# Cross-attention mask moved from the score matmuls into the row-maximum pass on the vector engine

A Trainium2 kernel in raw Bass, reviewed for correctness before it was run.

## The reference

~~~python
import numpy as np
import jax
import jax.numpy as jnp
def _softmax(x, axis=-1):
    return jax.nn.softmax(x, axis=axis)
def _gelu(x):
    return jax.nn.gelu(x, approximate=True)
def _silu(x):
    return jax.nn.silu(x)
def _sigmoid(x):
    return jax.nn.sigmoid(x)
def _layernorm(x, axis=-1, eps=1e-05):
    m = jnp.mean(x, axis=axis, keepdims=True)
    v = jnp.var(x, axis=axis, keepdims=True)
    return (x - m) / jnp.sqrt(v + eps)
def _scatter_add(tgt, idx, src, axis=0):
    return tgt.at[idx].add(src)
def _segment_sum(src, seg, n):
    return jax.ops.segment_sum(src, seg, n)
kernel_name = 'mk_decoder_preln_d1_seqx_r4_e38185'
def setup_inputs(seed: int=0):
    np.random.seed(seed)
    _w = jnp.asarray
    def _rec_inputs():
        import jax
        import jax.numpy as jnp
        _rk = jax.random.key(seed)
        x = -0.0002928 + 1 * jax.random.normal(jax.random.fold_in(_rk, 1), (32, 256, 256), jnp.float32)
        _lenS = 256 - jax.random.randint(jax.random.fold_in(_rk, 7), (32,), 0, max(1, 256 // 4) + 1, jnp.int32)
        _lenS2 = 256 - jax.random.randint(jax.random.fold_in(_rk, 8), (32,), 0, max(1, 256 // 4) + 1, jnp.int32)
        _ctx_1024P = jax.random.normal(jax.random.fold_in(_rk, 11), (32, 16, 256), jnp.float32)
        _ctx_1024c = jax.random.dirichlet(jax.random.fold_in(_rk, 511), 0.3 * jnp.ones((16,), jnp.float32), (32, 256))
        _ctx_1024t = jnp.einsum('bsk,bkd->bsd', _ctx_1024c, _ctx_1024P)
        _ctx_1024t = _ctx_1024t * jax.lax.rsqrt(jnp.mean(jnp.square(_ctx_1024t)) + 1e-12) * 0.953939
        ctx_1024 = -1.39393e-06 + 0.999914 * (_ctx_1024t + 0.3 * jax.random.normal(jax.random.fold_in(_rk, 611), (32, 256, 256), jnp.float32))
        _validS = jnp.arange(256)[None, :] < _lenS[:, None]
        _validS2 = jnp.arange(256)[None, :] < _lenS2[:, None]
        _causal = jnp.tril(jnp.ones((256, 256), dtype=bool))
        mask_1x1xSxS2_ik0 = jnp.where(jnp.broadcast_to(_validS2[0:1, None, None, :], (1, 1, 256, 256)), 0, 1).astype(jnp.int32)
        return (x, ctx_1024, mask_1x1xSxS2_ik0)
    x, ctx_1024, mask_1x1xSxS2_ik0 = _rec_inputs()
    def _L0_attn_setup():
        import jax, jax.numpy as jnp
        import numpy as np
        B, S, E = (4, 512, 256)
        H, KVH = (16, 4)
        D = E // H
        QL, KVL = (64, 32)
        ROPE_BASE = 10000.0
        def _rope(x):
            d = x.shape[-1]
            inv_freq = 1.0 / ROPE_BASE ** (jnp.arange(0, d, 2, dtype=jnp.float32) / d)
            t = jnp.arange(x.shape[1], dtype=jnp.float32)
            freqs = jnp.outer(t, inv_freq)
            cos = jnp.cos(freqs)[None, :, None, :].astype(x.dtype)
            sin = jnp.sin(freqs)[None, :, None, :].astype(x.dtype)
            x1, x2 = (x[..., ::2], x[..., 1::2])
            r1 = x1 * cos - x2 * sin
            r2 = x1 * sin + x2 * cos
            return jnp.stack([r1, r2], axis=-1).reshape(x.shape)
        key = jax.random.key(seed)
        ks = jax.random.split(key, 7)
        s = 0.02
        return {'x': jax.random.normal(ks[0], (B, S, E), dtype=jnp.float32), 'Wqa': jax.random.normal(ks[1], (E, QL), dtype=jnp.float32) * s, 'Wqb': jax.random.normal(ks[2], (QL, E), dtype=jnp.float32) * s, 'Wkva': jax.random.normal(ks[3], (E, KVL), dtype=jnp.float32) * s, 'Wkvb': jax.random.normal(ks[4], (KVL, KVH * D * 2), dtype=jnp.float32) * s, 'Wout': jax.random.normal(ks[5], (E, E), dtype=jnp.float32) * s, 'bout': jax.random.normal(ks[6], (E,), dtype=jnp.float32) * s}
    _L0_attn_all = _L0_attn_setup()
    _L0_attn_in = {k: v for k, v in _L0_attn_all.items() if k in ('Wqa', 'Wqb', 'Wkva', 'Wkvb', 'Wout', 'bout')}
    del _L0_attn_all
    def _L0_xattn_setup():
        import jax, jax.numpy as jnp
        import numpy as np
        import math
        B, S, D, H = (2, 512, 256, 16)
        DK = D // H
        def _split_heads(x):
            b, s, _ = x.shape
            return x.reshape(b, s, H, DK).transpose(0, 2, 1, 3)
        key = jax.random.key(seed)
        ks = jax.random.split(key, 12)
        std = 1.0 / math.sqrt(D)
        inp = {'q': jax.random.normal(ks[0], (B, S, D), jnp.float32), 'k': jax.random.normal(ks[1], (B, S, D), jnp.float32), 'v': jax.random.normal(ks[2], (B, S, D), jnp.float32), 'mask': jnp.tril(jnp.ones((S, S), jnp.int32))[None, None, :, :], 'wq': jax.random.normal(ks[3], (D, D), jnp.float32) * std, 'bq': jax.random.normal(ks[4], (D,), jnp.float32) * std, 'wk': jax.random.normal(ks[5], (D, D), jnp.float32) * std, 'bk': jax.random.normal(ks[6], (D,), jnp.float32) * std, 'wv': jax.random.normal(ks[7], (D, D), jnp.float32) * std, 'bv': jax.random.normal(ks[8], (D,), jnp.float32) * std, 'wo': jax.random.normal(ks[9], (D, D), jnp.float32) * std, 'bo': jax.random.normal(ks[10], (D,), jnp.float32) * std}
        return inp
    _L0_xattn_all = _L0_xattn_setup()
    _L0_xattn_in = {k: v for k, v in _L0_xattn_all.items() if k in ('wq', 'bq', 'wk', 'bk', 'wv', 'bv', 'wo', 'bo')}
    del _L0_xattn_all
    def _L0_ffn_setup():
        import jax, jax.numpy as jnp
        import numpy as np
        EXP_W, MAN_W = (4, 3)
        EXP_MAC, MAN_MAC = (5, 10)
        B, S, D = (8, 512, 256)
        H = 4 * D
        def float_quantize(x, exp, man):
            bias = 2 ** (exp - 1) - 1
            min_exp = 1 - bias
            max_val = (2.0 - 2.0 ** (-man)) * 2.0 ** bias
            ax = jnp.abs(x)
            e = jnp.floor(jnp.log2(jnp.where(ax > 0, ax, 1.0)))
            e = jnp.maximum(e, float(min_exp))
            scale = jnp.exp2(e - man)
            q = jnp.round(x / scale) * scale
            q = jnp.where(jnp.abs(q) > max_val, jnp.sign(x) * jnp.inf, q)
            return jnp.where(ax == 0, x, q)
        key = jax.random.key(seed)
        k = jax.random.split(key, 5)
        return {'x': jax.random.normal(k[0], (B, S, D), dtype=jnp.float32), 'w1': jax.random.normal(k[1], (H, D), dtype=jnp.float32) * 0.02, 'b1': jax.random.normal(k[2], (H,), dtype=jnp.float32) * 0.02, 'w2': jax.random.normal(k[3], (D, H), dtype=jnp.float32) * 0.02, 'b2': jax.random.normal(k[4], (D,), dtype=jnp.float32) * 0.02}
    _L0_ffn_all = _L0_ffn_setup()
    _L0_ffn_in = {k: v for k, v in _L0_ffn_all.items() if k in ('w1', 'b1', 'w2', 'b2')}
    del _L0_ffn_all
    return {'x': x, 'ctx_1024': ctx_1024, 'mask_1x1xSxS2_ik0': mask_1x1xSxS2_ik0, 'L0_attn_Wqa': _L0_attn_in['Wqa'], 'L0_attn_Wqb': _L0_attn_in['Wqb'], 'L0_attn_Wkva': _L0_attn_in['Wkva'], 'L0_attn_Wkvb': _L0_attn_in['Wkvb'], 'L0_attn_Wout': _L0_attn_in['Wout'], 'L0_attn_bout': _L0_attn_in['bout'], 'L0_xattn_wq': _L0_xattn_in['wq'], 'L0_xattn_bq': _L0_xattn_in['bq'], 'L0_xattn_wk': _L0_xattn_in['wk'], 'L0_xattn_bk': _L0_xattn_in['bk'], 'L0_xattn_wv': _L0_xattn_in['wv'], 'L0_xattn_bv': _L0_xattn_in['bv'], 'L0_xattn_wo': _L0_xattn_in['wo'], 'L0_xattn_bo': _L0_xattn_in['bo'], 'L0_ffn_w1': _L0_ffn_in['w1'], 'L0_ffn_b1': _L0_ffn_in['b1'], 'L0_ffn_w2': _L0_ffn_in['w2'], 'L0_ffn_b2': _L0_ffn_in['b2']}
def reference(x, ctx_1024, mask_1x1xSxS2_ik0, L0_attn_Wqa, L0_attn_Wqb, L0_attn_Wkva, L0_attn_Wkvb, L0_attn_Wout, L0_attn_bout, L0_xattn_wq, L0_xattn_bq, L0_xattn_wk, L0_xattn_bk, L0_xattn_wv, L0_xattn_bv, L0_xattn_wo, L0_xattn_bo, L0_ffn_w1, L0_ffn_b1, L0_ffn_w2, L0_ffn_b2):
    import jax
    import jax.numpy as jnp
    def _L0_attn_ref(x, Wqa, Wqb, Wkva, Wkvb, Wout, bout):
        import jax, jax.numpy as jnp
        import numpy as np
        B, S, E = (4, 512, 256)
        H, KVH = (16, 4)
        D = E // H
        QL, KVL = (64, 32)
        ROPE_BASE = 10000.0
        def _rope(x):
            d = x.shape[-1]
            inv_freq = 1.0 / ROPE_BASE ** (jnp.arange(0, d, 2, dtype=jnp.float32) / d)
            t = jnp.arange(x.shape[1], dtype=jnp.float32)
            freqs = jnp.outer(t, inv_freq)
            cos = jnp.cos(freqs)[None, :, None, :].astype(x.dtype)
            sin = jnp.sin(freqs)[None, :, None, :].astype(x.dtype)
            x1, x2 = (x[..., ::2], x[..., 1::2])
            r1 = x1 * cos - x2 * sin
            r2 = x1 * sin + x2 * cos
            return jnp.stack([r1, r2], axis=-1).reshape(x.shape)
        b, s, _ = x.shape
        scale = D ** (-0.5)
        q = (x @ Wqa @ Wqb).reshape(b, s, H, D)
        kv = (x @ Wkva @ Wkvb).reshape(b, s, KVH, D, 2)
        k, v = (kv[..., 0], kv[..., 1])
        q = _rope(q)
        k = _rope(k)
        g = H // KVH
        k = jnp.repeat(k, g, axis=2)
        v = jnp.repeat(v, g, axis=2)
        scores = jnp.einsum('bqhd,bkhd->bhqk', q, k) * scale
        causal = jnp.triu(jnp.ones((s, s), dtype=bool), k=1)
        scores = jnp.where(causal[None, None], -jnp.inf, scores)
        w = jax.nn.softmax(scores, axis=-1)
        out = jnp.einsum('bhqk,bkhd->bqhd', w, v).reshape(b, s, E)
        return out @ Wout + bout
    def _L0_xattn_ref(q, k, v, mask, wq, bq, wk, bk, wv, bv, wo, bo):
        import jax, jax.numpy as jnp
        import numpy as np
        import math
        B, S, D, H = (2, 512, 256, 16)
        DK = D // H
        def _split_heads(x):
            b, s, _ = x.shape
            return x.reshape(b, s, H, DK).transpose(0, 2, 1, 3)
        query = _split_heads(q @ wq.T + bq)
        key_h = _split_heads(k @ wk.T + bk)
        value = _split_heads(v @ wv.T + bv)
        scale = 1.0 / math.sqrt(DK)
        scores = jnp.einsum('bhqd,bhkd->bhqk', query, key_h) * scale
        scores = jnp.where(mask == 0, jnp.float32(-1000000000.0), scores)
        attn = jax.nn.softmax(scores, axis=-1)
        x = jnp.einsum('bhqk,bhkd->bhqd', attn, value)
        x = x.transpose(0, 2, 1, 3).reshape(q.shape[0], -1, H * DK)
        return x @ wo.T + bo
    def _L0_ffn_ref(x, w1, b1, w2, b2):
        import jax, jax.numpy as jnp
        import numpy as np
        EXP_W, MAN_W = (4, 3)
        EXP_MAC, MAN_MAC = (5, 10)
        B, S, D = (8, 512, 256)
        H = 4 * D
        def float_quantize(x, exp, man):
            bias = 2 ** (exp - 1) - 1
            min_exp = 1 - bias
            max_val = (2.0 - 2.0 ** (-man)) * 2.0 ** bias
            ax = jnp.abs(x)
            e = jnp.floor(jnp.log2(jnp.where(ax > 0, ax, 1.0)))
            e = jnp.maximum(e, float(min_exp))
            scale = jnp.exp2(e - man)
            q = jnp.round(x / scale) * scale
            q = jnp.where(jnp.abs(q) > max_val, jnp.sign(x) * jnp.inf, q)
            return jnp.where(ax == 0, x, q)
        h = jax.nn.relu(jnp.einsum('bsd,hd->bsh', x, w1) + b1)
        hq = float_quantize(h, EXP_W, MAN_W)
        wq = float_quantize(w2, EXP_W, MAN_W)
        bq = float_quantize(b2, EXP_MAC, MAN_MAC)
        out = jnp.einsum('bsh,dh->bsd', hq, wq) + bq
        out = float_quantize(out, EXP_MAC, MAN_MAC)
        return out
    x = x + _L0_attn_ref(_layernorm(x, axis=-1), L0_attn_Wqa, L0_attn_Wqb, L0_attn_Wkva, L0_attn_Wkvb, L0_attn_Wout, L0_attn_bout)
    x = x + _L0_xattn_ref(_layernorm(x, axis=-1), ctx_1024, ctx_1024, mask_1x1xSxS2_ik0, L0_xattn_wq, L0_xattn_bq, L0_xattn_wk, L0_xattn_bk, L0_xattn_wv, L0_xattn_bv, L0_xattn_wo, L0_xattn_bo)
    x = x + _L0_ffn_ref(_layernorm(x, axis=-1), L0_ffn_w1, L0_ffn_b1, L0_ffn_w2, L0_ffn_b2)
    return x
_drawn_inputs = setup_inputs
def setup_inputs(seed=0):
    import zlib
    import numpy as np
    out = dict(_drawn_inputs(seed))
    spreads = {}
    factors = {'L0_attn_Wqa': 8.0,
     'L0_attn_Wqb': 8.0,
     'L0_attn_Wkva': 8.0,
     'L0_attn_Wkvb': 8.0,
     'L0_attn_Wout': 8.0,
     'L0_attn_bout': 14.952,
     'L0_xattn_bq': 17.064,
     'L0_xattn_bk': 64.0,
     'L0_ffn_b1': 36.218,
     'L0_ffn_b2': 16.046,
     'L0_xattn_bv': 5.256,
     'L0_xattn_bo': 4.833}
    for name, (base, spread) in spreads.items():
        noise = np.random.default_rng([zlib.crc32(name.encode()), seed]).standard_normal(out[name].shape)
        drawn = base * np.exp(spread * noise) if base else spread * noise
        out[name] = jnp.asarray(drawn.astype(out[name].dtype))
    for name, factor in factors.items():
        out[name] = (out[name] * factor).astype(out[name].dtype)
    return out
~~~

## The kernel before

This version passed the check below.

Parts that the change does not touch are left out, as marked.

~~~python
import concourse.bass as bass
from concourse import mybir
from contextlib import ExitStack
BATCH, SEQ, DM = 32, 256, 256
HEADS, KV_HEADS, HD = 16, 4, 16
QL, KVL, HIDDEN = 64, 32, 1024
GB = 2
NG = BATCH // GB
TOK = GB * SEQ
NBLK = TOK // 128
NC = DM // 128
HT = HIDDEN // 128
HPT = 128 // HD
TERMS = 6
KROWS = TERMS * HD
SROWS = KROWS + 3
Q_PART = (0, 0, 0, 1, 1, 2)
K_PART = (0, 1, 2, 0, 1, 0)
UNITS = GB * 2
BIG = 1.0e30
EPS = 1e-5
SCALE = HD ** -0.5
PROLOGUE = ["xnT1_0", "xnT1_1", "qa", "q0", "q1", "k", "v_0", "v_1", "maskT", "keepT"]
def body_users(prev, nxt):
    def p(*names):
        return list(names) if prev else []
    def n(*names):
        return list(names) if nxt else []
    return (["k2_0"] + p("m2T_1", "o2t0", "o2t1", "o2t2", "o2t3")
            + ["v2_0", "k2_1"] + p("oT2_0", "oT2_1") + ["m1T_0"] + p("out2_0", "out2_1")
            + ["v2_1", "m1T_1", "o1t0", "o1t1"] + p("xnT3_0", "xnT3_1") + ["o1t2"] + p("h0") + ["o1t3"]
            + n("xnT1_0", "xnT1_1") + ["oT1_0", "oT1_1"] + n("qa") + ["out1_0", "out1_1"]
            + n("q0", "q1") + p("h1") + n("k", "v_0", "v_1") + ["xnT2_0", "xnT2_1"] + p("h2") + ["q2_0", "q2_1"]
            + p("h3", "h4", "h5", "h6", "h7") + ["m2T_0"] + p("ffn0", "ffn1"))
END_USERS = (["m2T_1", "o2t0", "o2t1", "o2t2", "oT2_0", "o2t3", "out2_0", "oT2_1", "out2_1", "xnT3_0", "xnT3_1"]
             + [f"h{t}" for t in range(HT)] + ["ffn0", "ffn1"])
class Step:
    def __init__(self, users, first, i=0, per_iteration=0):
        assert per_iteration % 2 == 0
        self.place = {name: first + n for n, name in enumerate(users)}
        self.i, self.half = i, per_iteration // 2
    def bank(self, name):
        return self.place[name] % 2
    def before(self, name):
        n = self.place[name] // 2
        return n + self.i * self.half if self.half else n
    def this(self, name):
        return self.before(name) + 1
def steps():
    pro = PROLOGUE
    first, mid, last = body_users(False, True), body_users(True, True), body_users(True, False)
    b1 = len(pro) + len(first)
    b_last = b1 + (NG - 2) * len(mid)
    def body(i):
        if isinstance(i, int):
            return Step(first, len(pro)) if i == 0 else Step(last, b_last)
        return Step(mid, b1 - len(mid), i, len(mid))
    return Step(pro, 0), body, Step(END_USERS, b_last + len(last))
def positive(value):
    return not isinstance(value, int) or value > 0
def layer(nc, d):
    f32, bf16, fp16, fp8, i32 = (mybir.dt.float32, mybir.dt.bfloat16, mybir.dt.float16, mybir.dt.float8e4,
                                 mybir.dt.int32)
    ALU, ACT, AX = mybir.AluOpType, mybir.ActivationFunctionType, mybir.AxisListType
    PRO, BODY, END = steps()
    x_v = d["x"].rearrange("(g b) (k p) d -> g p (b k) d", b=GB, p=128)
    ctx_v = d["ctx"]
    y_v = d["y"].rearrange("(g b) (k p) d -> g p (b k) d", b=GB, p=128)
    with ExitStack() as stack:
        def sb(name, shape, dt=f32):
            return stack.enter_context(nc.sbuf_tensor(name, shape, dt))
        def sem(name):
            return stack.enter_context(nc.semaphore(name))
        wa = sb("wa", [128, NC, QL + KVL])
        wqb = sb("wqb", [QL, NC, 128])
        wk1 = sb("wk1", [QL + KVL, KV_HEADS * HD])
        wv1 = sb("wv1", [QL + KVL, KV_HEADS * HD])
        wout = sb("wout", [128, NC, DM])
        wq2 = sb("wq2", [128, NC, DM])
        wk2 = sb("wk2", [128, NC, DM])
        wv2 = sb("wv2", [128, NC, DM])
        wo2 = sb("wo2", [128, NC, DM])
        w1 = sb("w1", [128, NC, HIDDEN])
        w2q = sb("w2q", [128, HT, DM], fp8)
        b1 = sb("b1", [128, HT])
        bq2 = sb("bq2", [128, NC])
        bk2 = sb("bk2", [128, NC])
        bout = sb("bout", [128, DM])
        bo2 = sb("bo2", [128, DM])
        bv2 = sb("bv2", [128, DM])
        b2q = sb("b2q", [1, DM], fp16)
        cosq = sb("cosq", [128, SEQ])
        sinq = sb("sinq", [128, SEQ])
        cosk = sb("cosk", [KV_HEADS * HD, SEQ])
        sink = sb("sink", [KV_HEADS * HD, SEQ])
        ident = sb("ident", [128, 128])
        identb = sb("identb", [128, 128], bf16)
        causal_q = sb("causal_q", [128, 128], bf16)
        causal_k = sb("causal_k", [128, 128], bf16)
        keep = sb("keep", [128, 2])
        nokeep = sb("nokeep", [128, 2])
        cross_q = sb("cross_q", [128, 2, SEQ], bf16)
        cross_k = sb("cross_k", [128, SEQ], bf16)
        cross_bound = sb("cross_bound", [128, 2, SEQ], bf16)
        keep_row = sb("keep_row", [128, SEQ])
        minus_half = sb("minus_half", [128, NBLK])
        ones16 = sb("ones16", [1, 128], fp16)
        carrier = sb("carrier", [128, HT + 1 + 6 * GB])
        x_in = sb("x_in", [128, NBLK, DM])
        x1b = sb("x1b", [128, NBLK, DM])
        x2 = sb("x2", [128, NBLK, DM])
        x3 = sb("x3", [128, NBLK, DM])
        ffn16 = sb("ffn16", [128, NBLK, DM], fp16)
        stats = sb("stats", [128, NBLK, 6])
        moments = sb("moments", [128, NBLK, 2])
        vareps = sb("vareps", [128, NBLK])
        rstd = sb("rstd", [128, NBLK])
        xn1 = sb("xn1", [128, NBLK, DM])
        xn = sb("xn", [128, NBLK, DM])
        xnT3 = sb("xnT3", [128, NC, TOK])
        ctxT = sb("ctxT", [128, NC, TOK])
        qaT = sb("qaT", [QL + KVL, TOK])
        q1f = sb("q1f", [128, NC, TOK])
        k1f = sb("k1f", [KV_HEADS * HD, TOK])
        k1s = sb("k1s", [KV_HEADS * HD, TOK])
        q2f = sb("q2f", [128, GB, NC, SEQ])
        oT = q2f[:, :, :, :].rearrange("p b c q -> p (b c q)").rearrange("p (c t) -> p c t", c=NC)
        k2f = sb("k2f", [128, NC, TOK])
        q1s = k2f
        q1p = sb("q1p", [128, 3, NC, TOK], bf16)
        k1p = sb("k1p", [KV_HEADS * HD, 3, TOK], bf16)
        q2p = sb("q2p", [128, 3, GB, NC, SEQ], bf16)
        k2p = sb("k2p", [128, 3, NC, TOK], bf16)
        Q1 = sb("Q1", [SROWS, HEADS, TOK], bf16)
        K1 = sb("K1", [SROWS, KV_HEADS, TOK], bf16)
        Q2 = sb("Q2", [SROWS, GB, HEADS, SEQ], bf16)
        K2 = sb("K2", [SROWS, HEADS, TOK], bf16)
        V1 = sb("V1", [128, NBLK, KV_HEADS, 32])
        V2 = sb("V2", [128, NBLK, HEADS, 32])
        negmax = sb("negmax", [128, NBLK, HEADS])
        negrest = sb("negrest", [128, NBLK, HEADS])
        negparts = [sb(f"negparts{n}", [128, NBLK, 128], bf16) for n in range(2)]
        negT = [sb(f"negT{n}", [3 * HEADS, TOK], bf16) for n in range(2)]
        P = sb("P", [128, 4, 1024])
# ... lines 145 to 152 left out
        inT = sb("inT", [128, NC, TOK])
        hq = sb("hq", [128, HT, TOK], fp8)
        score = [stack.enter_context(nc.psum_tensor(f"score{n}", [128, 2, 512], f32)) for n in range(2)]
        o_ps = [stack.enter_context(nc.psum_tensor(f"o_ps{n}", [128, 512], f32)) for n in range(2)]
        small = [stack.enter_context(nc.psum_tensor(f"small{n}", [128, 512], f32)) for n in range(2)]
# ... lines 158 to 165 left out
        score_full = [sem(f"score_full{n}") for n in range(2)]
        score_free = [sem(f"score_free{n}") for n in range(2)]
        o_free = [sem(f"o_free{n}") for n in range(2)]
        pv_done = sem("pv_done")
# ... lines 170 to 182 left out
        stacked = {n: sem(f"stacked_{n}") for n in ("q1", "k1", "k2")}
        stacked_q2 = [sem(f"stacked_q2_{b}") for b in range(GB)]
        neg_step = [sem(f"neg_step{n}") for n in range(2)]
        neg_stacked = [[sem(f"neg_stacked{n}_{b}") for b in range(GB)] for n in range(2)]
        rsum_ready = [sem(f"rsum_ready{n}") for n in range(2)]
        full = {"q1": q1f, "k1": k1f, "q2": q2f, "k2": k2f}
        parts = {"q1": q1p, "k1": k1p, "q2": q2p, "k2": k2p}
        stacks = {"q1": Q1, "k1": K1, "q2": Q2, "k2": K2}
        NEG_STEPS = 4
        LN_STEPS = 3
        N1, N2 = GB * 6, GB * 8
        TILE0 = {"S1": 0, "E1": N1, "S2": 2 * N1, "E2": 2 * N1 + N2}
        TILES = 2 * N1 + 2 * N2
        PV0 = {0: 0, 1: N1}
        PVS = N1 + N2
        assert TILES % 4 == 0 and PVS % 4 == 0
        TPU = (3, 4)
        FFN_FROM = 8
        LAG = 3
        BOUNDED = (N1 - 2, 3 * UNITS)
        def bounded(a, t):
            u, s = t // TPU[a], t % TPU[a]
            if a == 0:
                return t - (t > 2) if t not in (2, N1 - 1) else None
            return 3 * u + s if s < 3 else None
        def tile(phase, g, t):
# ... lines 209 to 218 left out
        LOADS_SELF = len(weights_self) + len(latent_rows)
        LOADS = len(weights)
        block = stack.enter_context(nc.Block())
        @block.sync
        def _(sp):
# ... lines 224 to 235 left out
            def put_query2(n, b, g):
                sp.wait_ge((part1, part2, part3)[n]["q2"], GB * g + b + 1)
                for t, p in enumerate(Q_PART):
                    if p == n:
                        sp.dma_start(Q2[HD * t:HD * t + HD, b].rearrange("d (h c) t -> d h (c t)", c=NC),
                                     q2p[:, n, b].rearrange("p c t -> p (c t)")).then_inc(stacked_q2[b], 16)
            def put_neg(st, a, b):
                name, at = f"m{a + 1}T_{b}", slice(SEQ * b, SEQ * b + SEQ)
                sp.wait_ge(small_free[st.bank(name)], st.this(name))
                to = Q1[KROWS:SROWS, :, at] if a == 0 else Q2[KROWS:SROWS, b]
                sp.dma_start(to, negT[a][:, at]).then_inc(neg_stacked[a][b], 16)
            sp.dma_start(x_in[:, :, :], x_v[0]).then_inc(x_loaded, 16)
            sp.wait_ge(loaded_self, 16 * LOADS_SELF)
# ... lines 249 to 299 left out
        def _(pool):
            G = nc.gpsimd
            G.memset(ident[:, :], 1.0).then_inc(made, 1)
            G.memset(identb[:, :], 1.0).then_inc(made, 1)
            G.memset(causal_q[:, :], 0.0).then_inc(made, 1)
            G.memset(causal_k[:, :], 0.0).then_inc(made, 1)
# ... lines 306 to 334 left out
            def add_ffn(st, g):
                pool.wait_ge(small_free[st.bank("ffn1")], st.this("ffn1"))
                pool.wait_ge(xn_ready[2], g + 1)
                G.tensor_tensor(x3[:, :, :], x3[:, :, :], ffn16[:, :, :], ALU.add).then_inc(y_ready, 1)
                pool.wait_ge(y_ready, g + 1)
                pool.dma_start(y_v[g], x3[:, :, :]).then_inc(y_stored, 16)
# ... lines 341 to 348 left out
            def rope_sum(name, s, g):
                pool.wait_ge(sine[name], g + 1)
                t = by_position(full[name])
                G.tensor_tensor(t, t, by_position(s), ALU.add).then_inc(whole[name], 1)
            def rest(name, g):
                pool.wait_ge(part1[name], g + 1)
                t = full[name]
                at = (slice(None),) * len(t.shape)
                G.tensor_tensor(t[at], t[at], parts[name][:, 0], ALU.subtract).then_inc(rest1[name], 1)
            def third(name, g):
                pool.wait_ge(part2[name], g + 1)
                t = full[name]
                at = (slice(None),) * len(t.shape)
                G.tensor_tensor(parts[name][:, 2], t[at], parts[name][:, 1], ALU.subtract).then_inc(part3[name], 1)
            def bound(g, t):
                b, before = tile("E1", g, t)
                pool.wait_ge(score_free[b], before + 1)
                heads = 4 if t % 3 < 2 else 8
                p = P[:, t % 4, :].rearrange("p (h q) -> p h q", h=heads)[:, :, 0:128]
# ... lines 368 to 412 left out
        def _(act):
            A = nc.scalar
# ... lines 415 to 427 left out
            def maxima(st, a, b):
# ... lines 429 to 431 left out
                bank, free = small[bk], small_free[bk]
                A.activation(negT[a][:, at], bank[:, :].bitcast(bf16)[0:3 * HEADS, 0:SEQ], ACT.Copy).then_inc(free, 1)
            def part(name, n, ready, done, g):
                act.wait_ge(ready[name], g + 1)
                t = full[name]
                A.activation(parts[name][:, n], t[(slice(None),) * len(t.shape)], ACT.Copy).then_inc(done[name], 1)
            def exponentials(st, a, g, with_keys=False):
                phase, n = ("E1", N1) if a == 0 else ("E2", N2)
                done = 0
# ... lines 441 to 447 left out
                for t in range(n):
                    b, before = tile(phase, g, t)
                    act.wait_ge(score_full[b], before + 1)
                    if positive(g * PVS + PV0[a] + t - 3):
                        act.wait_ge(pv_done, g * PVS + PV0[a] + t - 3)
                    A.activation(P[:, t % 4, :], score[b][:, :, :], ACT.Exp, scale=SCALE).then_inc(score_free[b], 1)
                    if t == 1 and with_keys:
                        keys(st, 0)
# ... lines 456 to 463 left out
            def hidden(st, tiles):
                for t in tiles:
# ... lines 466 to 469 left out
                    A.activation(hq[:, t, :], bank[:, :], ACT.Relu, bias=b1[:, t:t + 1],
                                 saturate=False).then_inc(free, 1)
            def values1(st):
                for r in range(2):
# ... lines 474 to 489 left out
            act.wait_ge(made, 13)
            A.activation(carrier[:, 0:1], minus_half[:, 0:1], ACT.Exp)
            turns(PRO, "xnT1_", inT)
            turn(PRO, "qa", qaT[:, :], rows=QL + KVL)
# ... lines 494 to 500 left out
            part("q1", 1, rest1, part2, 0)
            for t in (K1, K2):
                A.activation(t[KROWS:SROWS, :, :], minus_half[KROWS:SROWS, 0:1].unsqueeze(2).broadcast_to(
                    [SROWS - KROWS, t.shape[1], TOK]), ACT.Copy, scale=-2.0)
            act.wait_ge(loaded, 16 * LOADS)
            def body(i, prev, nxt):
                st = BODY(i)
                if prev:
                    exponentials(st, 1, i - 1, with_keys=True)
                else:
                    keys(st, 0)
                keys(st, 1)
# ... lines 513 to 529 left out
                if prev:
                    hidden(st, range(2, HT))
                if nxt:
                    part("q1", 0, whole, part1, i + 1)
# ... lines 534 to 538 left out
                if prev:
                    ffn_out(st, 0)
                    ffn_out(st, 1)
            body(0, False, True)
            with act.Fori(1, NG - 1) as i:
                body(i, True, True)
            body(NG - 1, True, False)
            exponentials(END, 1, NG - 1)
            for b in range(GB):
                bk = END.bank(f"oT2_{b}")
                act.wait_ge(small_full[bk], END.this(f"oT2_{b}"))
                bank, free = small[bk], small_free[bk]
                A.activation(inT[:, :, SEQ * b:SEQ * b + SEQ], bank[:, :].rearrange("p (c q) -> p c q", c=NC),
                             ACT.Copy).then_inc(free, 1)
            turns(END, "xnT3_", xnT3)
            hidden(END, range(HT))
            for r in range(2):
                ffn_out(END, r)
        @block.vector
        def _(dve):
            V = nc.vector
            def chain(ins, sem_, value):
                ins.then_inc(sem_, 1)
                dve.wait_ge(sem_, value)
            def block_stats(src, blocks):
                for k in blocks:
                    last = V.bn_stats(stats[:, k, :], src[:, k, :])
                return last
            def norm_stats(n, src, g, blocks=range(NBLK)):
                last = block_stats(src, blocks)
                chain(last, ln_step[n], LN_STEPS * g + 1)
                V.memset(carrier[:, HT:HT + 1], 0.0)
                for k in range(NBLK):
                    last = V.bn_aggr(moments[:, k, :], stats[:, k, :])
                chain(last, ln_step[n], LN_STEPS * g + 2)
                V.tensor_scalar(vareps[:, :], moments[:, :, 1], EPS, None, ALU.add).then_inc(ln_step[n], 1)
            def norm_apply(n, src, g):
                dve.wait_ge(rstd_ready[n], g + 1)
                for k in range(NBLK):
                    last = V.tensor_scalar((xn1 if n == 0 else xn)[:, k, :], src[:, k, :], moments[:, k, 0:1], rstd[:, k:k + 1],
                                           ALU.subtract, ALU.mult)
                last.then_inc(xn_ready[n], 1)
            def row_max(a, g, t):
                b, before = tile(("S1", "S2")[a], g, t)
                dve.wait_ge(score_full[b], before + 1)
                s = score[b][:, :, :].rearrange("p c n -> p (c n)")
                if a == 0 and t % 6 >= 4:
                    k, h, w = 2 * (t // 6), 8 * (t % 6 - 4), 128
                elif a == 0:
                    k, h, w = 2 * (t // 6) + 1, 4 * (t % 6), SEQ
                else:
                    k, h, w = t // 4, 4 * (t % 4), SEQ
                V.tensor_reduce(negmax[:, k, h:h + 1024 // w], s.rearrange("p (h w) -> p h w", w=w), AX.X,
                                ALU.max, negate=True).then_inc(score_free[b], 1)
            def cut_max(a, g, t, b):
                for last in (t, t - 1):
                    n, before = tile(("S1", "S2")[a], g, last)
                    dve.wait_ge(score_free[n], before + 1)
                blocks, at = slice(NBLK // GB * b, NBLK // GB * (b + 1)), NEG_STEPS * (GB * g + b)
                m, r = negmax[:, blocks, :], negrest[:, blocks, :]
                p = [negparts[a][:, blocks, HEADS * k:HEADS * k + HEADS] for k in range(3)]
                chain(V.tensor_copy(p[0], m), neg_step[a], at + 1)
                V.tensor_tensor(r, m, p[0], ALU.subtract).then_inc(neg_step[a], 1)
                chain(V.tensor_tensor(p[1], m, p[0], ALU.subtract), neg_step[a], at + 3)
                V.tensor_tensor(p[2], r, p[1], ALU.subtract).then_inc(neg_step[a], 1)
            def normalise(st, a, u, g):
                bk = st.bank(f"o{a + 1}t{u}")
                dve.wait_ge(small_full[bk], st.this(f"o{a + 1}t{u}"))
                bank, free = small[bk], small_free[bk]
                s = bank[:, :].rearrange("p (k h n) -> p k h n", k=2, n=32)
                b, gp = u // 2, u % 2
                V.reciprocal(rsum[:, u % 2, :, :], s[:, :, :, HD]).then_inc(rsum_ready[a], 1)
                dve.wait_ge(rsum_ready[a], UNITS * g + u + 1)
                out = o[:, 2 * b:2 * b + 2, 128 * gp:128 * gp + 128].rearrange("p k (h n) -> p k h n", n=HD)
                V.tensor_tensor(out, s[:, :, :, 0:HD],
                                rsum[:, u % 2, :, :].unsqueeze(3).broadcast_to([128, 2, 8, HD]),
                                ALU.mult).then_inc(free, 1)
            def bound(g, t):
                b, before = tile("E2", g, t)
                dve.wait_ge(score_free[b], before + 1)
                p = P[:, t % 4, :].rearrange("p (h q) -> p h q", h=4)
                V.tensor_tensor(p, p, cross_bound[:, t % 2, :].unsqueeze(1).broadcast_to([128, 4, SEQ]),
                                ALU.min).then_inc(probs_masked[1], 1)
            def turns(st, name, out):
                for c in range(NC):
                    bk = st.bank(f"{name}{c}")
                    dve.wait_ge(small_full[bk], st.this(f"{name}{c}"))
                    bank, free = small[bk], small_free[bk]
                    V.tensor_copy(out[:, c, :], bank[:, :]).then_inc(free, 1)
            def residual(st, name, r, out, src):
# ... lines 629 to 631 left out
                V.tensor_tensor(out[:, 2 * r:2 * r + 2, :], bank[:, :].rearrange("p (k n) -> p k n", k=2),
                                src[:, 2 * r:2 * r + 2, :], ALU.add).then_inc(free, 1)
            def residual_done(st, name, r):
                dve.wait_ge(small_free[st.bank(f"{name}_{r}")], st.this(f"{name}_{r}"))
# ... lines 636 to 652 left out
            def query2(st, g, b):
# ... lines 654 to 656 left out
                for c in range(NC):
                    last = V.scalar_tensor_tensor(q2f[:, b, c, :], bank[:, SEQ * c:SEQ * c + SEQ], bq2[:, c:c + 1],
                                                  keep_row[:, :], ALU.add, ALU.mult)
                last.then_inc(free, 1)
            def query2_first(st, g, b):
                dve.wait_ge(small_free[st.bank(f"q2_{b}")], st.this(f"q2_{b}"))
                V.tensor_copy(q2p[:, 0, b], q2f[:, b]).then_inc(part1["q2"], 1)
            def query2_parts(g, b):
                at = GB * g + b + 1
                dve.wait_ge(part1["q2"], at)
                V.tensor_tensor(q2f[:, b], q2f[:, b], q2p[:, 0, b], ALU.subtract).then_inc(rest1["q2"], 1)
                dve.wait_ge(rest1["q2"], at)
                V.tensor_copy(q2p[:, 1, b], q2f[:, b]).then_inc(part2["q2"], 1)
                dve.wait_ge(part2["q2"], at)
                V.tensor_tensor(q2p[:, 2, b], q2f[:, b], q2p[:, 1, b], ALU.subtract).then_inc(part3["q2"], 1)
            def values2(st, r):
# ... lines 673 to 675 left out
                for k in range(2):
                    last = V.tensor_tensor(V2[:, 2 * r + k, :, 0:HD],
                                           bank[:, 256 * k:256 * k + 256].rearrange("p (h n) -> p h n", n=HD),
                                           bv2[:, :].rearrange("p (h n) -> p h n", n=HD), ALU.add)
                last.then_inc(free, 1)
            dve.wait_ge(x_loaded, 16)
# ... lines 682 to 691 left out
            dve.wait_ge(sine["q1"], 1)
            V.tensor_tensor(q, q, other, ALU.add).then_inc(whole["q1"], 1)
            V.memset(ones16[:, :], 1.0)
            dve.wait_ge(loaded, 16 * LOADS)
# ... lines 696 to 707 left out
            chain(V.tensor_scalar(maskf[:, :, :], maskf[:, :, :], -1.0, BIG, ALU.add, ALU.mult), mask_step, 6)
            V.tensor_copy(cross_q[:, :, :], maskf[:, :, :]).then_inc(mask_step, 1)
            bk = PRO.bank("maskT")
            dve.wait_ge(small_full[bk], PRO.this("maskT"))
# ... lines 712 to 802 left out
            for r in range(2):
                dve.wait_ge(small_free[END.bank(f"ffn{r}")], END.this(f"ffn{r}"))
                at = slice(2 * r, 2 * r + 2)
                V.tensor_tensor(x3[:, at, :], x3[:, at, :], ffn16[:, at, :], ALU.add).then_inc(y_ready, 1)
        @block.tensor
        def _(pe):
            T = nc.tensor
            def again(m, n):
                ap = m[:, :]
                return ap.unsqueeze(1).broadcast_to([128, n, ap.shape[1]])
            def turned(st, name, src, c):
                bk = st.bank(name)
# ... lines 815 to 822 left out
            def features(st, name, w, src, cols, only=None):
# ... lines 824 to 826 left out
                if only in (None, 0):
                    pe.wait_ge(small_free[bk], st.before(name))
                for c in range(NC) if only is None else [only]:
                    last = T.matmul(bank[0:rows, :], w[:, c, cols], src[:, c, :], start=c == 0, stop=c == NC - 1)
                if only in (None, NC - 1):
# ... lines 832 to 855 left out
            def value1(st, r):
# ... lines 857 to 860 left out
                for k in range(2):
                    at = 128 * (2 * r + k)
                    last = T.matmul(bank[:, n * k:n * k + n], qaT[QL:QL + KVL, at:at + 128], wv1[QL:QL + KVL, :],
                                    start=True, stop=True, tile_position=(QL, 0))
                last.then_inc(filled, 1)
            def self_scores(g, tiles):
                for t in tiles:
                    b, s = t // 6, t % 6
                    n, before = tile("S1", g, t)
                    if positive(before):
                        pe.wait_ge(score_free[n], before)
                    if s < 4:
                        for j in range(4):
                            T.matmul(score[n][:, j // 2, SEQ * (j % 2):SEQ * (j % 2) + SEQ],
                                     Q1[0:KROWS, 4 * s + j, SEQ * b + 128:SEQ * b + 256],
                                     K1[0:KROWS, s, SEQ * b:SEQ * b + SEQ], start=j % 2 == 0, stop=False,
                                     skip_group_check=True)
                        for c in range(2):
                            last = T.matmul(score[n][:, c, :].rearrange("p (h k) -> p h k", h=2)[:, :, 128:256],
                                            identb[:, :], again(causal_q, 2), start=False, stop=True,
                                            skip_group_check=True)
                    else:
                        for j in range(8):
                            h = 8 * (s - 4) + j
                            T.matmul(score[n][:, j // 4, 128 * (j % 4):128 * (j % 4) + 128],
                                     Q1[0:KROWS, h, SEQ * b:SEQ * b + 128], K1[0:KROWS, h // 4, SEQ * b:SEQ * b + 128],
                                     start=j % 4 == 0, stop=False, skip_group_check=True)
                        for c in range(2):
                            last = T.matmul(score[n][:, c, :], identb[:, :],
                                            again(causal_q, 4), start=False, stop=True,
                                            skip_group_check=True)
                    last.then_inc(score_full[n], 1)
            def cross_scores(g, tiles):
                for t in tiles:
                    k, hg = t // 4, t % 4
                    b = k // 2
                    n, before = tile("S2", g, t)
                    if positive(before):
                        pe.wait_ge(score_free[n], before)
                    for c in range(2):
                        for j in range(2):
                            h = 4 * hg + 2 * c + j
                            T.matmul(score[n][:, c, SEQ * j:SEQ * j + SEQ],
                                     Q2[0:KROWS, b, h, 128 * (k % 2):128 * (k % 2) + 128],
                                     K2[0:KROWS, h, SEQ * b:SEQ * b + SEQ], start=j == 0, stop=False,
                                     skip_group_check=True)
                    for c in range(2):
                        last = T.matmul(score[n][:, c, :], identb[:, :],
                                        again(cross_q[:, k % 2, :], 2), start=False, stop=True,
                                        skip_group_check=True)
                    last.then_inc(score_full[n], 1)
            def self_shifted(g, t):
                u, s = t // 3, t % 3
                b, gp = u // 2, u % 2
                n, before = tile("E1", g, t)
                if positive(before):
                    pe.wait_ge(score_free[n], before)
                for c in range(2):
                    if s < 2:
                        kh = 2 * gp + s
                        last = T.matmul(score[n][:, c, :], K1[:, kh, SEQ * b:SEQ * b + 128],
                                        Q1[:, 4 * kh + 2 * c:4 * kh + 2 * c + 2, SEQ * b:SEQ * b + SEQ], start=True,
                                        stop=True, skip_group_check=True)
                    else:
                        kh = 2 * gp + c
                        last = T.matmul(score[n][:, c, :], K1[:, kh, SEQ * b + 128:SEQ * b + 256],
                                        Q1[:, 4 * kh:4 * kh + 4, SEQ * b + 128:SEQ * b + 256], start=True,
                                        stop=bounded(0, t) is not None, skip_group_check=True)
                if bounded(0, t) is None:
                    for c in range(2):
                        last = T.matmul(score[n][:, c, :], identb[:, :], again(causal_k, 4), start=False, stop=True,
                                        skip_group_check=True)
                last.then_inc(score_full[n], 1)
            def cross_shifted(g, t):
                u, s = t // 4, t % 4
                b, hg, kb = u // 2, 2 * (u % 2) + s // 2, s % 2
                n, before = tile("E2", g, t)
                if positive(before):
                    pe.wait_ge(score_free[n], before)
                for c in range(2):
                    for j in range(2):
                        h = 4 * hg + 2 * c + j
                        last = T.matmul(score[n][:, c, SEQ * j:SEQ * j + SEQ],
                                        K2[:, h, SEQ * b + 128 * kb:SEQ * b + 128 * kb + 128],
                                        Q2[:, b, h, :], start=j == 0,
                                        stop=bounded(1, t) is not None, skip_group_check=True)
                if bounded(1, t) is None:
                    for c in range(2):
                        last = T.matmul(score[n][:, c, :], identb[:, :], again(cross_k, 2), start=False, stop=True,
                                        skip_group_check=True)
                last.then_inc(score_full[n], 1)
            def times_v(a, g, t):
# ... lines 953 to 959 left out
                if m is None:
                    n, before = tile("E1" if a == 0 else "E2", g, t)
                    pe.wait_ge(score_free[n], before + 1)
                else:
                    pe.wait_ge(probs_masked[a], g * BOUNDED[a] + m + 1)
                end = s == TPU[a] - 1
                if a == 0 and s == 2:
                    runs = [(gg, 128, V1[:, 2 * b + 1, 2 * (u % 2) + gg, :], P[:, t % 4, 512 * gg + 128 * j:512 * gg + 128 * j + 128], j)
                            for gg in range(2) for j in range(4)]
                elif a == 0:
                    runs = [(s, 0, V1[:, 2 * b, 2 * (u % 2) + s, :], P[:, t % 4, SEQ * j:SEQ * j + SEQ], j) for j in range(4)]
                else:
                    gg, kb = s // 2, s % 2
                    runs = [(gg, 0, V2[:, 2 * b + kb, 4 * (2 * (u % 2) + gg) + j, :], P[:, t % 4, SEQ * j:SEQ * j + SEQ], j)
                            for j in range(4)]
                for gg, q0, v, p, j in runs:
                    last = T.matmul(o_ps[ob][32 * j:32 * j + 32, SEQ * gg + q0:SEQ * gg + SEQ], v, p, start=s == 0,
                                    stop=end, tile_position=(0, 32 * j), skip_group_check=True)
                last.then_inc(pv_done, 1)
            def unit_turn(st, a, g, u):
# ... lines 980 to 989 left out
            def attend(st, a, g, at_end):
                n = N1 if a == 0 else N2
                shifted = self_shifted if a == 0 else cross_shifted
                for t in range(n + LAG):
                    if t in (0, n // 2):
                        pe.wait_ge(neg_stacked[a][0 if t == 0 else 1], 16 * (g + 1))
                    if t < n:
                        shifted(g, t)
                    if t == 1 and at_end == "scores":
                        pe.wait_ge(ctx_loaded, 16 * (g + 2))
                        key2(st, 0)
                    if t == 1 and a == 0:
                        tokens(st, "v2", ctxT, wv2, 1)
                    if t == 2:
                        turn_max(st, a, g, 1)
                    if at_end == "norm3" and t == n:
                        pe.wait_ge(xn_ready[2], g)
                    if at_end == "norm3" and n <= t < n + NC:
                        turned(st, f"xnT3_{t - n}", xn, t - n)
                    if at_end == "scores" and t == n:
# ... lines 1010 to 1035 left out
            def turn_max(st, a, g, b):
# ... lines 1037 to 1039 left out
                bank, filled = small[bk], small_full[bk]
                pe.wait_ge(neg_step[a], NEG_STEPS * (GB * g + b + 1))
                for k in range(NBLK // GB):
                    last = T.transpose(bank[:, :].bitcast(bf16)[:, 128 * k:128 * k + 128],
# ... lines 1044 to 1102 left out
            def body(i, prev, nxt):
# ... lines 1104 to 1176 left out
                for t in range(N2):
                    if t % (N2 // GB) == 0:
                        pe.wait_ge(stacked_q2[t // (N2 // GB)], 16 * TERMS * (i + 1))
                    cross_scores(i, [t])
                    if prev and t < 6:
                        hidden_part(st, HT - 2 + (t + 2) // 4, (t + 2) % 4)
                    elif prev and FFN_FROM <= t < FFN_FROM + 8:
                        if t == FFN_FROM:
                            pe.wait_ge(small_free[st.bank(f"h{HT - 1}")], st.this(f"h{HT - 1}"))
                        ffn_out(st, (t - FFN_FROM) // 4, [(t - FFN_FROM) % 4])
                    if t == N2 // 2 + 2:
# ... lines 1188 to 1217 left out
            hidden(END, range(HT))
            pe.wait_ge(small_free[END.bank(f"h{HT - 1}")], END.this(f"h{HT - 1}"))
            for r in range(2):
                ffn_out(END, r)
# ... lines 1222 to 1256 left out
def kernel(**inputs):
# ... lines 1258 to 1262 left out
    d = {k: nc.dram_tensor(f"in_{k}", v.shape, mybir.dt.from_np(v.dtype), kind="ExternalInput").ap()
         for k, v in arrays.items()}
    d["y"] = nc.dram_tensor("out_y", (BATCH, SEQ, DM), mybir.dt.float32, kind="ExternalOutput").ap()
# ... lines 1266 to 1269 left out
~~~

## The change

The first pass over the cross-attention scores only needs each row's maximum, yet the tensor engine spends two extra matmuls per tile adding the mask through an identity. The change drops those matmuls. The vector engine now adds the mask and takes the negated maximum in one fused instruction per head: `-1 * (score + cross_q)` reduced by `min` from `MOST`. The elementwise result is not needed and goes to two slots of `P`, which are idle in that pass. Two new columns of `carrier` hold a small memset placed after the semaphore wait.

~~~diff
--- before.py
+++ after.py
@@ -17,8 +17,9 @@
 Q_PART = (0, 0, 0, 1, 1, 2)
 K_PART = (0, 1, 2, 0, 1, 0)
 UNITS = GB * 2
 BIG = 1.0e30
+MOST = 3.0e38
 EPS = 1e-5
 SCALE = HD ** -0.5
 PROLOGUE = ["xnT1_0", "xnT1_1", "qa", "q0", "q1", "k", "v_0", "v_1", "maskT", "keepT"]
 def body_users(prev, nxt):
@@ -104,9 +105,9 @@
         cross_bound = sb("cross_bound", [128, 2, SEQ], bf16)
         keep_row = sb("keep_row", [128, SEQ])
         minus_half = sb("minus_half", [128, NBLK])
         ones16 = sb("ones16", [1, 128], fp16)
-        carrier = sb("carrier", [128, HT + 1 + 6 * GB])
+        carrier = sb("carrier", [128, HT + 3 + 6 * GB])
         x_in = sb("x_in", [128, NBLK, DM])
         x1b = sb("x1b", [128, NBLK, DM])
         x2 = sb("x2", [128, NBLK, DM])
         x3 = sb("x3", [128, NBLK, DM])
@@ -580,15 +581,23 @@
                 last.then_inc(xn_ready[n], 1)
             def row_max(a, g, t):
                 b, before = tile(("S1", "S2")[a], g, t)
                 dve.wait_ge(score_full[b], before + 1)
+                if a == 1:
+                    k, h = t // 4, 4 * (t % 4)
+                    at = HT + 1 + 6 * GB + t % 2
+                    V.memset(carrier[:, at:at + 1], 0.0)
+                    for j in range(4):
+                        last = V.tensor_tensor_reduce(P[:, 2 + t % 2, SEQ * j:SEQ * j + SEQ], score[b][:, j // 2, SEQ * (j % 2):SEQ * (j % 2) + SEQ],
+                                                      cross_q[:, k % 2, :], -1.0, MOST, ALU.add, ALU.min,
+                                                      negmax[:, k, h + j:h + j + 1])
+                    last.then_inc(score_free[b], 1)
+                    return
                 s = score[b][:, :, :].rearrange("p c n -> p (c n)")
-                if a == 0 and t % 6 >= 4:
+                if t % 6 >= 4:
                     k, h, w = 2 * (t // 6), 8 * (t % 6 - 4), 128
-                elif a == 0:
+                else:
                     k, h, w = 2 * (t // 6) + 1, 4 * (t % 6), SEQ
-                else:
-                    k, h, w = t // 4, 4 * (t % 4), SEQ
                 V.tensor_reduce(negmax[:, k, h:h + 1024 // w], s.rearrange("p (h w) -> p h w", w=w), AX.X,
                                 ALU.max, negate=True).then_inc(score_free[b], 1)
             def cut_max(a, g, t, b):
                 for last in (t, t - 1):
@@ -899,16 +908,12 @@
                         pe.wait_ge(score_free[n], before)
                     for c in range(2):
                         for j in range(2):
                             h = 4 * hg + 2 * c + j
-                            T.matmul(score[n][:, c, SEQ * j:SEQ * j + SEQ],
-                                     Q2[0:KROWS, b, h, 128 * (k % 2):128 * (k % 2) + 128],
-                                     K2[0:KROWS, h, SEQ * b:SEQ * b + SEQ], start=j == 0, stop=False,
-                                     skip_group_check=True)
-                    for c in range(2):
-                        last = T.matmul(score[n][:, c, :], identb[:, :],
-                                        again(cross_q[:, k % 2, :], 2), start=False, stop=True,
-                                        skip_group_check=True)
+                            last = T.matmul(score[n][:, c, SEQ * j:SEQ * j + SEQ],
+                                            Q2[0:KROWS, b, h, 128 * (k % 2):128 * (k % 2) + 128],
+                                            K2[0:KROWS, h, SEQ * b:SEQ * b + SEQ], start=j == 0, stop=True,
+                                            skip_group_check=True)
                     last.then_inc(score_full[n], 1)
             def self_shifted(g, t):
                 u, s = t // 3, t % 3
                 b, gp = u // 2, u % 2
~~~

## The check

The check is the build for the chip, then a run in the instruction-level simulator with its race detector on. The run must end, and the outputs must be finite and agree with the reference within bounds. The ways it can end:

A. it passes
B. a data race: two accesses to the same memory (SBUF, PSUM or DRAM) that nothing orders, a PSUM bank conflict among them
C. a semaphore race: a wait that different increments can meet, or an increment or clear that is not ordered with a wait and can change what the wait sees
D. deadlock or hang: instructions wait on each other for ever, whether the build finds the cycle, the simulator stops, or the run times out
E. NaN or inf turns up in an output or on the way
F. wrong values: finite, but they differ from the reference by more than the check allows
G. a read of memory that was never written or still holds another tile's data, or an access out of bounds
H. the build refuses the kernel: no space, an operand or instruction that the hardware rules do not allow, or a check of the builder such as low-precision accumulation
I. the chip stops the program with an error

## The review, before the run

**Scratch writes into `P` (highest risk).** `row_max(1, …)` now writes `P[:, 2 + t % 2, …]`, a buffer shared by ScalarE, GpSimd, VectorE and TensorE.

- Earlier users: E1 has N1 = 12 tiles, so its last tiles 10 and 11 sit in slots 2 and 3. TensorE reads them in `times_v`. `attend` runs `n + LAG` trips, so those reads are issued before `cross_scores(i, 0)`. S2 also needs `stacked_q2`, which depends on the whole self-attention output. VectorE waits for `score_full`, which TensorE raises after those reads. The ScalarE and GpSimd writes precede the same reads through `score_free` and `probs_masked`.
- Later users: ScalarE writes slot 2 at E2 tile 2 and slot 3 at tile 3. S2 has 16 tiles; tiles 14 and 15 are the last in score buffers 0 and 1. `cross_shifted` for E2 tiles 0 and 1 waits `score_free[n] >= before`, which counts them. TensorE is in order, so `score_full` for E2 tiles 2 and 3 follows every scratch write.
- Scratch against scratch: S2 tiles t and t+2 share a slot and a score buffer. Tile t+2's `score_full` requires tile t's `score_free`, so the rewrite is ordered. The two new `carrier` columns follow the same parity.

**Semaphore counts.** Each tile still raises `score_full[n]` once, on the last of four matmuls, and `score_free[b]` once, on the last of four reductions. VectorE runs in order, so that last increment covers all four. `tile()` needs no change.

**`negmax`.** The old reduction over the flattened tile gave window 2c+j to head 4·(t%4)+2c+j. The new loop reads `score[b][:, j // 2, SEQ * (j % 2):…]` and writes column `h + j`, the same mapping. `cut_max` waits for tiles t and t−1, so it covers both score buffers. The self-attention branch keeps its meaning once a == 1 returns early.

**`cross_q` read by VectorE.** VectorE wrote it in the prologue with an increment of `mask_step`. The earlier version passed with TensorE reading `cross_q`, so TensorE is already ordered after that write, and `score_full` carries the order back. The layout [query, block, key] with `k % 2` is unchanged.

**PSUM groups.** Head j = 0 starts the bank and j = 1 writes the other 256 columns with `start=False`. The PSUM page says the bits there are clear, so the write overwrites. Bounded tiles of `cross_shifted` already use this form with `stop=True` on both.

**Operand rules.** One input is PSUM and the other SBUF, as the PSUM page's limit of one PSUM tensor input requires. All operands start at partition 0, so the quadrant rule is satisfied. Shapes are [128, 256] for both inputs and the output, and [128, 1] for the accumulator. A bf16 second input beside fp32 already occurs in VectorE's `bound`.

**Numerics.** Unmasked keys add 0, so the maximum is exact. Masked keys become about +1e30 after the scale and lose the `min`. `MOST` = 3e38 exceeds the 1e30 of masked keys and is finite in fp32. The discarded output is finite as well.

**Space.** `carrier` grows from 21 to 23 words, 8 bytes per partition. The `HT + 1 + 6 * GB + t % 2` indices are 21 and 22, inside the tile.

**Least trusted place.** The positional call `tensor_tensor_reduce(out, in0, in1, -1.0, MOST, ALU.add, ALU.min, accum)` is new to the visible code. It is right only if the scale applies after the add and `MOST` seeds the reduction. A scale on the first input alone would give −1e30 for masked keys and break every partly masked row. The argument order and the `add`/`min` pair must also be accepted by the build. The choice of −1, `min` and a large seed fits the expected definition, and the memset after the wait matches the one before `bn_aggr`.

Chances: A 0.77, B 0.05, C 0.01, D 0.02, E 0.02, F 0.05, G 0.01, H 0.06, I 0.01.

Forecast: A.

## The result

The version passed the check. It also gave the right result on a Trainium2 chip.

## An earlier try

An earlier version of this change failed with a data race:

~~~text
RaceCondition: Single-core race (core 0)
WRITE(masked) without proper synchronization with prior op WRITE(masked) which is DVE instruction #115, but this WRITE is only synchronized with DVE instructions through #113.
Prior Instruction I-1429 : DVE TENSOR_TENSOR_REDUCE_ADD_MIN wait:S[score_full0]>=13 out=[dt.bfloat16@masked_set:[[256, 128], [1, 256]], dt.float32@negmax_set:[[64, 128], [1, 1]]] in=[dt.float32@score0_set:[[1024, 128], [1, 256]], dt.bfloat16@cross_q_set:[[512, 128], [1, 256]], 300000000000000000000000000000000000000, -1] isa_opcode=174 verify=True op_name=TENSOR_TENSOR_REDUCE_ADD_MIN rd1_en=True subdim=0 shape=CustomDveShape.TTSS imm2=0.0 row=1 perf_max=0 stateful=False 
Current Instruction I-1430 : DVE TENSOR_TENSOR_REDUCE_ADD_MIN out=[dt.bfloat16@masked_set:[[256, 128], [1, 256]], dt.float32@negmax_set+1:[[64, 128], [1, 1]]] in=[dt.float32@score0_set+256:[[1024, 128], [1, 256]], dt.bfloat16@cross_q_set:[[512, 128], [1, 256]], 300000000000000000000000000000000000000, -1] isa_opcode=174 verify=True op_name=TENSOR_TENSOR_REDUCE_ADD_MIN rd1_en=True subdim=0 shape=CustomDveShape.TTSS imm2=0.0 row=1 perf_max=0 stateful=False 
~~~

From that version to this one:

~~~diff
--- before.py
+++ after.py
@@ -95,25 +95,24 @@
         cosk = sb("cosk", [KV_HEADS * HD, SEQ])
         sink = sb("sink", [KV_HEADS * HD, SEQ])
         ident = sb("ident", [128, 128])
         identb = sb("identb", [128, 128], bf16)
         causal_q = sb("causal_q", [128, 128], bf16)
         causal_k = sb("causal_k", [128, 128], bf16)
         keep = sb("keep", [128, 2])
         nokeep = sb("nokeep", [128, 2])
         cross_q = sb("cross_q", [128, 2, SEQ], bf16)
-        masked = sb("masked", [128, SEQ], bf16)
         cross_k = sb("cross_k", [128, SEQ], bf16)
         cross_bound = sb("cross_bound", [128, 2, SEQ], bf16)
         keep_row = sb("keep_row", [128, SEQ])
         minus_half = sb("minus_half", [128, NBLK])
         ones16 = sb("ones16", [1, 128], fp16)
-        carrier = sb("carrier", [128, HT + 1 + 6 * GB])
+        carrier = sb("carrier", [128, HT + 3 + 6 * GB])
         x_in = sb("x_in", [128, NBLK, DM])
         x1b = sb("x1b", [128, NBLK, DM])
         x2 = sb("x2", [128, NBLK, DM])
         x3 = sb("x3", [128, NBLK, DM])
         ffn16 = sb("ffn16", [128, NBLK, DM], fp16)
         stats = sb("stats", [128, NBLK, 6])
         moments = sb("moments", [128, NBLK, 2])
         vareps = sb("vareps", [128, NBLK])
         rstd = sb("rstd", [128, NBLK])
@@ -579,20 +578,22 @@
                 for k in range(NBLK):
                     last = V.tensor_scalar((xn1 if n == 0 else xn)[:, k, :], src[:, k, :], moments[:, k, 0:1], rstd[:, k:k + 1],
                                            ALU.subtract, ALU.mult)
                 last.then_inc(xn_ready[n], 1)
             def row_max(a, g, t):
                 b, before = tile(("S1", "S2")[a], g, t)
                 dve.wait_ge(score_full[b], before + 1)
                 if a == 1:
                     k, h = t // 4, 4 * (t % 4)
+                    at = HT + 1 + 6 * GB + t % 2
+                    V.memset(carrier[:, at:at + 1], 0.0)
                     for j in range(4):
-                        last = V.tensor_tensor_reduce(masked[:, :], score[b][:, j // 2, SEQ * (j % 2):SEQ * (j % 2) + SEQ],
+                        last = V.tensor_tensor_reduce(P[:, 2 + t % 2, SEQ * j:SEQ * j + SEQ], score[b][:, j // 2, SEQ * (j % 2):SEQ * (j % 2) + SEQ],
                                                       cross_q[:, k % 2, :], -1.0, MOST, ALU.add, ALU.min,
                                                       negmax[:, k, h + j:h + j + 1])
                     last.then_inc(score_free[b], 1)
                     return
                 s = score[b][:, :, :].rearrange("p c n -> p (c n)")
                 if t % 6 >= 4:
                     k, h, w = 2 * (t // 6), 8 * (t % 6 - 4), 128
                 else:
                     k, h, w = 2 * (t // 6) + 1, 4 * (t % 6), SEQ
~~~

## Which parts matter

Each of these was run through the same check:

- the change without its part at lines 584 to 590 (from `s = score[b][:, :, :].rearrange("p c n -> p (c n)")`) of the kernel before: passed the check
- the change without its part at lines 903 to 910 (from `T.matmul(score[n][:, c, SEQ * j:SEQ * j + SEQ],`) of the kernel before: passed the check

## Why

**Scratch writes within one tile.** The elementwise result of `tensor_tensor_reduce` is never used, but it still occupies memory. The earlier try sent all four heads to one buffer, `masked[:, :]`, and the detector refused the second write. The report shows the pair: outputs `negmax_set` and `negmax_set+1`, inputs `score0_set` and `score0_set+256`, hence heads j = 0 and j = 1 of one tile. Its wait, `S[score_full0]>=13`, fits S2 tile 0 of group 0: 24 tiles precede it, twelve per score buffer.

Both instructions run on VectorE in program order, yet the detector asked for synchronization. The passing version writes `P[:, 2 + t % 2, SEQ * j:SEQ * j + SEQ]`, so the four heads touch disjoint windows of 256 columns. That removes the reported pair.

**Scratch writes across tiles.** Tile t+1 waits for `score_full` of the other score buffer. TensorE raised that after `score_free` of tile t−1, not of tile t, so that wait does not order t+1's scratch writes after t's. The `t % 2` slot keeps them apart. Tile t+2 shares the slot and the score buffer with t, and the chain `score_free` → TensorE → `score_full` orders it. From the code, one slot for all tiles would leave neighbours unordered by that wait; that variant was not run.

**`P` lent between passes.** E1 tiles 10 and 11 last used slots 2 and 3. TensorE issues their `times_v` reads before the S2 scores, and VectorE waits for the `score_full` of those scores. Afterwards E2 tiles 0 and 1 are numbers 40 and 41 of the group and wait for 20 releases of their score buffer, which include S2 tiles 14 and 15. After S2, ScalarE first writes slots 2 and 3 at E2 tiles 2 and 3, later in TensorE's order. The pass agrees.

**Release of the score buffer.** Only the fourth reduction carries `score_free`. VectorE order lets it stand for all four. An increment on an earlier head would have freed the buffer while later heads still read it; not run.

**Numbers.** The mask keeps only positions at or beyond `_lenS2[0]`, which is at least 192, so every row has at least 192 masked keys. If −1.0 scaled the score before the add, each would give about −1e30 and win the `min` in every row. The correct results fit scaling after the add: masked keys become about +1e30 and lose to any kept key. The seed `MOST` exceeds both.

**What the runs with a part left out show.** With the new row-maximum branch removed, nothing masks S2 and the plain reduction takes the maximum over all keys; it passed. Softmax does not change under a common shift, so a larger shift is harmless until the kept exponentials underflow. With the mask matmuls kept, the mask is added twice: masked keys reach about 2e30, still below `MOST`, and kept keys are unaffected; it passed too. So neither part needs the other here, and the check does not pin down the mask in the maximum.

**Not settled.** The windows, the slot parity, the move into `P` and the `V.memset` on `carrier` arrived together. No run removes one alone. The memset comes first after the wait, where the earlier report shows the wait on the first reduction; whether it is needed is not shown. Whether the inputs include a row where a masked score far exceeds all kept ones is not shown.

## On a chip

A simulator pass alone leaves open whether silicon applies the fused instruction's scale, seed and `min` as simulated; the right result reported on a Trainium2 chip shows that the outputs came right for the inputs run, but does not test each of the three by itself. The `start=False` write of the second head relies on the `has_written` behaviour that the Trainium skill's PSUM page reports as measured on trn2. Nothing shown gives the time saved.

## The review in hindsight

The forecast was right. The deciding step was following `P` through E1, S2 and E2 with slot and release counts, together with the chain from tile t to t+2.

There is a real gap in "Scratch against scratch: S2 tiles t and t+2 share a slot". It treats each tile's output as one write. The four reductions of one tile, back to back with no wait between them, were never compared with each other, nor was tile t with t+1. These are the closest writes, and the earlier try failed on exactly the first kind. The lines that close both were printed: `SEQ * j:SEQ * j + SEQ` separates the heads and `2 + t % 2` separates neighbours.

The least trusted place, the argument order and the scale, was reasonable to doubt. The remark that the memset "matches the one before `bn_aggr`" notes a likeness and explains no need; the runs leave that open as well.

## What to carry to other kernels

When a fused instruction brings an output nobody reads, treat that output as a real write: two successive VectorE instructions that dump into the same bytes with no semaphore between them were a data race to the detector here, although they run in program order. Give each instruction its own window, and give each tile its own slot as far back as its wait does not reach. When a version with a part left out also passes, the check does not test that part's numerical purpose, so argue that from the arithmetic.
